# A change to a kernel

A Trainium2 kernel in raw Bass. Each change is traced through the code before it is run; then its result is given, and at the end why.

## The inputs

The reference program's inputs, by name, type and shape:

~~~text
L0_attn_x: float32 [2, 1024, 128]
L0_attn_time_maa_x: float32 [128]
L0_attn_time_maa: float32 [4, 1, 1, 128]
L0_attn_maa_w1: float32 [128, 128]
L0_attn_maa_w2: float32 [4, 32, 128]
L0_attn_decay_w1: float32 [64, 128]
L0_attn_decay_w2: float32 [64, 128]
L0_attn_aaa_w1: float32 [16, 128]
L0_attn_aaa_w2: float32 [16, 128]
L0_attn_kkk_w1: float32 [16, 128]
L0_attn_kkk_w2: float32 [16, 128]
L0_attn_gate_w1: float32 [128, 128]
L0_attn_gate_w2: float32 [128, 128]
L0_attn_ma_w1: float32 [16, 128]
L0_attn_ma_w2: float32 [16, 128]
L0_attn_mk_w1: float32 [16, 128]
L0_attn_mk_w2: float32 [16, 128]
L0_attn_time_decay: float32 [128]
L0_attn_time_faaaa: float32 [128]
L0_attn_time_aaaaa: float32 [128]
L0_attn_time_misc_a: float32 [128]
L0_attn_time_misc_k: float32 [128]
L0_attn_Wr: float32 [128, 128]
L0_attn_Wk: float32 [128, 128]
L0_attn_Wv: float32 [128, 128]
L0_attn_Wo: float32 [128, 128]
L0_attn_ln_w: float32 [128]
L0_attn_ln_b: float32 [128]
L0_ffn_Wqkv: float32 [6, 128, 3072]
L0_ffn_q_scale: float32 [6, 64]
L0_ffn_k_scale: float32 [6, 64]
L0_ffn_Wo: float32 [6, 1024, 128]
L0_ffn_ln_g: float32 [6, 128]
L0_ffn_ln_b: float32 [6, 128]
L0_ffn_W1: float32 [6, 128, 682]
L0_ffn_b1: float32 [6, 682]
L0_ffn_W2: float32 [6, 341, 128]
L0_ffn_b2: float32 [6, 128]
~~~

## The kernel

This version passes the check below. Parts that the changes do not touch are left out, as marked.

~~~python
from collections import namedtuple
from contextlib import ExitStack
import numpy as np
import concourse.bass as bass
from concourse import mybir
from concourse.bass import ds
F32 = mybir.dt.float32
BF16 = mybir.dt.bfloat16
ALU = mybir.AluOpType
ACT = mybir.ActivationFunctionType
AX = mybir.AxisListType.X
P = 128
B, T, C = 2, 1024, 128
N = B * T
HEADS, HS = 16, 8
GROUP = 512
GROUPS = N // GROUP
CHUNK = 32
CHUNKS = N // CHUNK
SEQ_CHUNKS = T // CHUNK
Y_EPS, NORM_FLOOR, LN_EPS = 0.00064, 1e-12, 1e-5
DEPTH, DH, WINDOW = 6, 64, 32
AH = 16
INNER = AH * DH
PAIRS = AH // 2
FF = int(C * 4 * 2 / 3)
FF_PARTS = [(at, min(P, FF - at)) for at in range(0, FF, P)]
BLOCKS = N // P
SEQ_BLOCKS = T // P
# ... lines 30 to 33 left out
class Signal:
    def __init__(self, signals, name, per=1, credit=0):
        self.sem, self.per, self.credit = signals.semaphore(name), per, credit
    def after(self, turn, part=None):
        return (turn + self.credit) * self.per + (self.per if part is None else part)
class PhaseSignals(ExitStack):
# ... lines 40 to 42 left out
    def semaphore(self, name):
# ... lines 44 to 46 left out
        sem = self.semaphore(name)
# ... lines 48 to 65 left out
V_MAAX, V_MAA, V_DECAY, V_AAAAA, V_MISCA, V_MISCK, V_FAAAA, V_LNW, V_LNB, V_ONE, V_YEPS, V_LNEPS, V_FLOOR, V_NFLOOR, V_NAAAAA = \
# ... lines 67 to 70 left out
def build_projections(nc, a, t, loads, banks, v_dram, v_rep, xx, mix):
    with PhaseSignals(nc) as sems, ExitStack() as ctx:
        def sig(name, **kw):
            return Signal(sems, name, **kw)
# ... lines 75 to 87 left out
        xm_made = [sig(f"xm_made{g}") for g in range(4)]
# ... lines 89 to 117 left out
        def cols(tile, j):
# ... lines 119 to 226 left out
        def _(act):
# ... lines 228 to 239 left out
            for name, j in order:
                if name in ("a", "g2"):
                    act.wait_ge(done[name].sem, j + 1)
                if name == "a":
# ... lines 244 to 246 left out
                    nc.scalar.activation(unheld[:, g_of[j]], bank("a", j)[:, :], ACT.Sigmoid, scale=-1.0,
                                         bias=vecs[:, V_NAAAAA:V_NAAAAA + 1]).then_inc(a_made.sem, 1)
# ... lines 249 to 260 left out
                for out, (r0, r1), func, column in outs:
                    bias = 0.0 if column is None else vecs[r0:r1, column:column + 1]
                    nc.scalar.activation(out[r0:r1, cols(out, j)], bank(name, j)[r0:r1, :], func, bias=bias).then_inc(made.sem, 1)
def build_steps(nc, a, sems, ctx, t, banks, v_dram, v_rep, state, y, zy, x_mid, x):
    def sig(name, **kw):
        return Signal(sems, name, **kw)
    def sb(name, shape):
        return ctx.enter_context(nc.sbuf_tensor(name, shape, F32))
    W = HS * CHUNKS
    RATE = float(np.exp(-0.5))
# ... lines 271 to 295 left out
    EIGHT, QUAD, HEADS_IN = 8, 32, 4
# ... lines 297 to 316 left out
        sig(n) for n in ("stat_made", "mv_made", "ln_log", "ln_made", "normed", "mid_turned", "x_copied"))
    U_BANKS, Y_BANKS, S_BANKS = (banks[0], banks[1]), (banks[2], banks[3]), (banks[4], banks[5])
# ... lines 319 to 321 left out
    O_BANKS = CHAIN_BANKS
    PART_BANKS, CENTRE_BANKS, VAR_BANKS = (banks[7], banks[4], banks[0], banks[5]), (banks[2], banks[0]), (banks[3], banks[7])
# ... lines 324 to 349 left out
    def sync(sp):
        for j in range(1, GROUPS):
            if j >= 2:
                sp.wait_ge(vk_added.sem, STEPS * (j - 1))
            for h in range(HEADS):
                part = slice(HS * h, HS * (h + 1))
# ... lines 356 to 361 left out
    def scalar(act):
# ... lines 363 to 387 left out
        def decays(j):
            nc.scalar.activation(decay[:, CHUNKS + GROUP * j:CHUNKS + GROUP * (j + 1)], t["w"][:, g_of[j]], ACT.Exp,
                                 scale=-RATE).then_inc(decay_made.sem, 1)
# ... lines 391 to 420 left out
        def shift_bonus(j):
            act.wait_ge(bonus_made.sem, GROUPS)
            out = bonus[:, g_of[j]]
            nc.scalar.activation(out, out, ACT.Identity, bias=vecs[:, V_LNB:V_LNB + 1]).then_inc(bonus_shifted.sem, 1)
# ... lines 425 to 427 left out
        def inverse_y(j):
            act.wait_ge(var_product.sem, place(j) + 1)
            nc.scalar.activation(ysq[:, g_of[j]], VAR_BANKS[place(j) % 2][:, :], ACT.Ln, scale=1.0 / HS,
                                 bias=vecs[:, V_YEPS:V_YEPS + 1]).then_inc(y_log.sem, 1)
            act.wait_ge(y_log.sem, place(j) + 1)
            nc.scalar.activation(ysq[:, g_of[j]], ysq[:, g_of[j]], ACT.Exp, scale=-0.5).then_inc(y_recip.sem, 1)
        def inverse_ln(j):
            var = ln_mv[:, PER * j:PER * (j + 1), 1]
            act.wait_ge(mv_made.sem, PER * (place(j) + 1))
            nc.scalar.activation(var, var, ACT.Ln, bias=vecs[:, V_LNEPS:V_LNEPS + 1]).then_inc(ln_log.sem, 1)
            act.wait_ge(ln_log.sem, place(j) + 1)
            nc.scalar.activation(var, var, ACT.Exp, scale=-0.5).then_inc(ln_made.sem, 1)
        def copy_x(j):
# ... lines 441 to 443 left out
            for part, at in ((slice(0, 64), t0), (slice(64, P), t0 + 1)):
                nc.scalar.activation(x[part, s, at:at + GROUP], CENTRE_BANKS[place(j) % 2][part, :], ACT.Copy).then_inc(x_copied.sem, 1)
# ... lines 446 to 485 left out
    def vector(dve):
        nc.vector.memset(decay[:, 0:CHUNKS], 1.0).then_inc(edged.sem, 1)
        nc.vector.tensor_scalar(bonus_ones[:, :], t["headones"][:, :], vecs[:, V_FAAAA:V_FAAAA + 1], None, ALU.mult).then_inc(constants_made.sem, 1)
        nc.vector.scalar_tensor_tensor(out=head_centring[:, :], in0=t["headones"][:, :], scalar=-1.0 / HS, in1=t["ident"][:, :],
                                       op0=ALU.mult, op1=ALU.add).then_inc(constants_made.sem, 1)
        nc.vector.tensor_copy(rows(S_BANKS[1][:, :]), t["rowmask"][:, :].unsqueeze(2).to_broadcast([P, HS, CHUNKS])).then_inc(s_set.sem, 1)
        def soft_sum(j):
            dve.wait_ge(z_log.sem, j + 1)
            dve.wait_ge(z_relu.sem, j + 1)
            nc.vector.tensor_tensor(Z_BANK[:, :], Z_BANK[:, :], relu_z[:, :], ALU.add).then_inc(soft.sem, 1)
        def soft_gate(j):
            dve.wait_ge(soft.sem, soft.after(j, 1))
            nc.vector.scalar_tensor_tensor(out=Z_BANK[:, :], in0=Z_BANK[:, :], scalar=0.5, in1=t["mk"][:, g_of[j]],
                                           op0=ALU.add, op1=ALU.mult).then_inc(soft.sem, 1)
        def soft_growth(j):
            dve.wait_ge(soft.sem, soft.after(j, 2))
            nc.vector.scalar_tensor_tensor(out=Z_BANK[:, :], in0=t["w"][:, g_of[j]], scalar=RATE, in1=Z_BANK[:, :],
                                           op0=ALU.mult, op1=ALU.subtract).then_inc(soft.sem, 1)
        def unit_kk(j):
            dve.wait_ge(kk_norm.sem, j + 1)
            nc.vector.tensor_tensor(KK_BANK[:, :], KK_BANK[:, :], t["kkraw"][:, g_of[j]], ALU.mult).then_inc(kk_unit.sem, 1)
        def gated_kk(j):
# ... lines 508 to 510 left out
            nc.vector.tensor_tensor(ka[:, :], KK_BANK[:, :], t["a"][:, g_of[j]], ALU.mult).then_inc(kk_gated.sem, 1)
        def steps_a(j):
# ... lines 513 to 516 left out
            nc.vector.tensor_tensor(a_step[:, g_of[j]], KK_BANK[:, :], decay[:, g_of[j]], ALU.mult).then_inc(a_made.sem, 1)
        def steps_k(j):
            dve.wait_ge(gain_made.sem, j + 1)
            nc.vector.tensor_tensor(k_step[:, g_of[j]], Z_BANK[:, :], t["k"][:, g_of[j]], ALU.mult).then_inc(k_made.sem, 1)
        def steps_b(j):
            dve.wait_ge(growth_made.sem, j + 1)
            dve.wait_ge(kk_gated.sem, j + 1)
            nc.vector.scalar_tensor_tensor(out=b_step[:, g_of[j]], in0=Z_BANK[:, :], scalar=-1.0, in1=ka[:, :],
                                           op0=ALU.mult, op1=ALU.mult).then_inc(b_made.sem, 1)
        def steps_r(j):
            dve.wait_ge(decay_again.sem, j + 1)
            nc.vector.tensor_tensor(r_step[:, g_of[j]], Z_BANK[:, :], t["r"][:, g_of[j]], ALU.mult).then_inc(r_made.sem, 1)
        def times_a(p, l):
# ... lines 530 to 536 left out
            nc.vector.tensor_tensor(rows(m[:, p, :]), rows(S_BANKS[p][:, :]), step(a_step, l), ALU.mult).then_inc(s_a[p].sem, 1)
        def times_b(p, l):
            dve.wait_ge(u_product[p].sem, l + p)
            dve.wait_ge(b_made.sem, l // STEPS + 1)
            nc.vector.tensor_tensor(rows(ub[:, p, :]), rows(U_BANKS[p][:, :]), step(b_step, l), ALU.mult).then_inc(ub_made[p].sem, 1)
        def renew0(l):
            if l:
                dve.wait_ge(vk_added.sem, l + 1)
                dve.wait_ge(s_copied.sem, l)
                nc.vector.tensor_tensor(S_BANKS[0][:, :], S_BANKS[0][:, :], ubvk[:, :], ALU.add).then_inc(s_new[0].sem, 1)
# ... lines 547 to 549 left out
        def renew1(l):
            dve.wait_ge(ub_made[1].sem, l + 1)
            nc.vector.tensor_tensor(S_BANKS[1][:, :], S_BANKS[1][:, :], ub[:, 1, :], ALU.add).then_inc(s_new[1].sem, 1)
        def times_r(l):
# ... lines 554 to 557 left out
            nc.vector.tensor_tensor(m2[:, l % 2, :, 1, :], rows(S_BANKS[1][:, :]), step(r_step, l), ALU.mult).then_inc(s_r[1].sem, 1)
# ... lines 559 to 570 left out
        def end_g():
            dve.wait_ge(s_new[1].sem, CHUNK)
            dve.wait_ge(ub_made[0].sem, CHUNK - 1)
            nc.vector.tensor_tensor(rows(G_BANK[:, :]), rows(S_BANKS[1][:, :]), last, ALU.mult).then_inc(g_set.sem, 1)
        def spread_g_first(s):
# ... lines 576 to 579 left out
            nc.vector.tensor_tensor(by_heads(spread[:, cs, :]), in_heads(g, EIGHT), head_mask(EIGHT), ALU.mult).then_inc(g_spread_first.sem, 1)
# ... lines 581 to 588 left out
        def end_h():
            dve.wait_ge(s_copied.sem, CHUNK)
            dve.wait_ge(s_new[0].sem, CHUNK)
            nc.vector.tensor_tensor(rows(state[:, 0, :]), rows(S_BANKS[0][:, :]), last, ALU.mult).then_inc(ended.sem, 1)
# ... lines 593 to 615 left out
        def next_start(n):
            for s in range(B):
# ... lines 618 to 621 left out
                nc.vector.tensor_tensor(start[:, c + 1, :], CHAIN_BANKS[s][:, 0:HS], H[:, c, :], ALU.add).then_inc(started.sem, 1)
        def whole_y(j):
            dve.wait_ge(y_part.sem, place(j) + 1)
            nc.vector.tensor_tensor(y[:, g_of[j]], PART_BANKS[j][:, :], y[:, g_of[j]], ALU.add).then_inc(y_full.sem, 1)
        def unit_y(j):
            dve.wait_ge(y_recip.sem, place(j) + 1)
            nc.vector.scalar_tensor_tensor(out=yc[:, g_of[j]], in0=CENTRE_BANKS[place(j) % 2][:, :], scalar=vecs[:, V_LNW:V_LNW + 1],
                                           in1=ysq[:, g_of[j]], op0=ALU.mult, op1=ALU.mult).then_inc(y_unit.sem, 1)
        def gate_y(j):
# ... lines 631 to 633 left out
            nc.vector.tensor_tensor(y_j, y_j, bonus[:, g_of[j]], ALU.add).then_inc(y_biased.sem, 1)
            dve.wait_ge(y_biased.sem, place(j) + 1)
            nc.vector.tensor_tensor(y_j, y_j, t["g"][:, g_of[j]], ALU.mult).then_inc(y_gated.sem, 1)
        def add_x(j):
# ... lines 638 to 640 left out
            nc.vector.tensor_tensor(x_j, O_BANKS[place(j) % 2][:, :].rearrange("p (n c) -> p n c", c=C), x_j, ALU.add).then_inc(summed.sem, 1)
# ... lines 642 to 647 left out
        def norm_x(j):
            dve.wait_ge(ln_made.sem, place(j) + 1)
            for n in range(PER * j, PER * (j + 1)):
                nc.vector.tensor_scalar(x_mid[:, n, :], x_tok[:, n, :], ln_mv[:, n, 0:1], ln_mv[:, n, 1:2],
                                        ALU.subtract, ALU.mult).then_inc(normed.sem, 1)
# ... lines 653 to 681 left out
    def gpsimd(pool):
        def times_k(l):
# ... lines 684 to 687 left out
            nc.gpsimd.tensor_tensor(out=vk_of(l), in0=vk_of(l), in1=step(k_step, l), op=ALU.mult).then_inc(vk_made.sem, 1)
        def add_vk(l):
# ... lines 690 to 693 left out
            nc.gpsimd.tensor_tensor(out=rows(ubvk[:, :]), in0=rows(ub[:, 0, :]), in1=vk_of(l), op=ALU.add).then_inc(vk_added.sem, 1)
        def times_r(l):
# ... lines 696 to 699 left out
            nc.gpsimd.tensor_tensor(out=m2[:, l % 2, :, 0, :], in0=rows(s_copy[:, l % 2, :]), in1=step(r_step, l), op=ALU.mult).then_inc(s_r[0].sem, 1)
        def r_times_k(j):
            pool.wait_ge(r_made.sem, j + 1)
            nc.gpsimd.tensor_tensor(out=rk[:, g_of[j]], in0=r_step[:, g_of[j]], in1=k_step[:, g_of[j]], op=ALU.mult).then_inc(rk_made.sem, 1)
# ... lines 704 to 716 left out
        def spread_g(e, s):
# ... lines 718 to 720 left out
            nc.gpsimd.tensor_tensor(out=by_heads(spread[:, cs, :]), in0=in_heads(g, EIGHT), in1=head_mask(EIGHT), op=ALU.mult).then_inc(g_spread.sem, 1)
        def spread_start(c0, c1):
# ... lines 723 to 725 left out
            for s in range(B):
# ... lines 727 to 729 left out
                nc.gpsimd.tensor_tensor(out=by_heads(spread[:, cs, :]), in0=in_heads(start[:, cs, :], c1 - c0), in1=head_mask(c1 - c0),
                                        op=ALU.mult).then_inc(start_spread.sem, 1)
        def make_bonus(j):
            pool.wait_ge(rk_read.sem, j + 1)
            pool.wait_ge(ub_made[1].sem, CHUNK)
            nc.gpsimd.tensor_tensor(out=by_token(bonus, j), in0=by_step(rk[:, g_of[j]]), in1=by_step(t["v"][:, g_of[j]]),
                                    op=ALU.mult).then_inc(bonus_made.sem, 1)
# ... lines 737 to 748 left out
    def tensor(pe):
# ... lines 750 to 790 left out
        def last_y(i):
# ... lines 792 to 795 left out
            mm = nc.tensor.matmul(Y_BANKS[(CHUNK - 1) % 2][:, 0:2 * CHUNKS], t["collect"][:, P * i:P * (i + 1)],
                                  m2[:, (CHUNK - 1) % 2, i, :, :].rearrange("p s c -> p (s c)"), start=(i == 0), stop=(i == HS - 1))
            if i == HS - 1:
                mm.then_inc(y_product.sem, 1)
        def quads(out, left, right, cols):
            for q in range(P // QUAD):
                part = slice(QUAD * q, QUAD * (q + 1))
                mm = nc.tensor.matmul(out[part, cols], left[part], right[part], start=True, stop=True, skip_group_check=True)
            return mm
        def chain(n):
            for s in range(B):
# ... lines 807 to 815 left out
                quads(CHAIN_BANKS[s], prop[:, c, :], start[:, c, :], slice(0, HS)).then_inc(chain_product.sem, 1)
        def part_of_starts(c0, c1):
            for n in range(c0, c1):
                for s in range(B):
# ... lines 820 to 827 left out
                    mm = quads(PART_BANKS[j], spread[:, SEQ_CHUNKS * s + n, :], zy[:, s, CHUNK * n:CHUNK * (n + 1)], slice(at, at + CHUNK))
                    if n % (SEQ_CHUNKS // 2) == SEQ_CHUNKS // 2 - 1:
                        mm.then_inc(y_part.sem, 1)
# ... lines 831 to 842 left out
        def project(j):
# ... lines 844 to 848 left out
            for i, n in enumerate(range(PER * j, PER * (j + 1))):
                mm = nc.tensor.matmul(O_BANKS[place(j) % 2][:, C * i:C * (i + 1)], yc[:, P * n:P * (n + 1)], t["w_o"][:, :], start=True, stop=True)
            mm.then_inc(o_product.sem, 1)
        def turn_x(j):
# ... lines 853 to 855 left out
            for i, n in enumerate(range(PER * j, PER * (j + 1))):
# ... lines 857 to 895 left out
PAIR = 2
BLOCK_PAIRS = BLOCKS // PAIR
PT = PAIR * P
RING = WINDOW + PAIR * P
V_SLOTS = 4
QUARTERS = PAIRS // 2
LAYER_WIDTHS = (("wqkv", 3 * INNER), ("wo", INNER), ("w1", 2 * FF), ("w2", len(FF_PARTS) * C), ("qk_gain", 4 * DH))
def build_stream(nc, a, sems, ctx, banks, x, x_mid, early, mixed, out):
    def sb(name, shape, dt=F32):
        return ctx.enter_context(nc.sbuf_tensor(name, list(shape), dt))
    def sig(name, per=1, credit=2):
        return Signal(sems, name, per, credit)
    def two(name, shape):
        return [sb(f"{name}{u}", shape) for u in range(2)]
    ident, masks_f, spread_f, norm_gb, eps, b1, b2, tables, spread16, mask16, centring, mean_ones, floor, minus_floor = (
        early[n] for n in ("ident", "mask_f", "spread_f", "norm_gb", "eps", "b1", "b2", "tables", "spread16", "mask16", "centring", "mean_ones",
                           "floor", "minus_floor"))
    xf = sb("xf", (P, N))
    wqkv, wo, w1, w2, qk_gain = ((early[name], sb(f"{name}_1", (P, width))) for name, width in LAYER_WIDTHS)
    gains, v_tok = two("gains", (P, 4, DH)), [sb(f"v_tok{u}", (P, INNER)) for u in range(V_SLOTS)]
    squares = sb("squares", (P, 2 * INNER))
    rot = sb("rot", (P, 3, 2 * INNER))
    turned, qk, rnorm = rot[:, 1, :], (rot[:, 0, :], rot[:, 2, :]), two("rnorm", (P, 2 * AH))
    q_T, k_T = sb("q_T", (P, PAIRS, P)), sb("k_T", (P, PAIRS, RING))
    v_shift = two("v_shift", (P, INNER))
    probs, p_T = two("probs", (P, PAIRS, 2, DH)), two("p_T", (P, 2, AH, WINDOW))
    p_blocks = sb("p_blocks", (P, 2, AH, WINDOW))
# ... lines 923 to 929 stand in the diff
    LAYER_LOADS = 5
    w_loaded = sig("w_loaded", per=16 * LAYER_LOADS, credit=0)
    cleared = sig("cleared", credit=0)
    CLEARED = 2
    cleared_early = sig("cleared_early", credit=0)
    CLEARED_EARLY = 3
    x_ready = sig("x_ready", per=2, credit=BLOCK_PAIRS)
    gains_made = sig("gains_made")
    qk_product, v_product, squared = sig("qk_product", per=4), sig("st_v_product", per=2), sig("squared", per=4)
    rotated, rot_added, ss_made, above_floor = sig("rotated", per=4), sig("rot_added", per=4), sig("ss_made", per=2), sig("above_floor")
    rnorm_log, rnorm_made, qk_made, v_read = sig("rnorm_log"), sig("rnorm_made"), sig("qk_made", per=2), sig("v_read", per=2)
    v_placed, p_placed = sig("v_placed", per=2 * 16), sig("p_placed", per=2 * WINDOWS * 16)
    q_turned, qT_made, k_turned, kT_made, halo_made = sig("q_turned", per=2), sig("qT_made", per=2), sig("k_turned", per=2), sig("kT_made", per=2), sig("halo_made")
    s_product, peak_made, shifted, exp_made = sig("s_product"), sig("peak_made", per=2), sig("shifted", per=2), sig("exp_made")
    total_made, p_normed, p_turned = sig("total_made", per=2), sig("p_normed"), sig("p_turned")
# ... lines 945 to 951 stand in the diff
    QK_BANKS = Q_BANKS + K_BANKS
    S_BANKS, T_BANKS = (banks[4], banks[5]), (banks[6], banks[7])
    LAST = STREAM - 1
    LAST_PAIR = LAST // PAIR
    LAST_S_BANKS, BESIDE_FF_BANK, FINAL_BANKS = (banks[0], banks[1]), banks[2], S_BANKS
    FINAL_PARTS = ((0, 4), (4, 8), (8, 12), (12, 14), (14, 16))
    final_stats, final_mv = sb("fi_stats", (P, BLOCKS, 6)), sb("fi_mv", (P, BLOCKS, 2))
    f_turned, f_added, f_counted, f_gathered, f_log, f_inverted, f_normed, f_stored = (
        sig(n, credit=0) for n in ("fi_turned", "fi_added", "fi_counted", "fi_gathered", "fi_log", "fi_inverted", "fi_normed", "fi_stored"))
# ... lines 961 to 964 left out
    def ff_bank(m):
        return BESIDE_FF_BANK if m == LAST_PAIR - 1 else FF_BANK
    def layer_cols(tile, n, width, at=0, size=None):
        return tile[(n // BLOCKS) % 2][:, at:at + (width if size is None else size)]
# ... lines 969 to 973 left out
    def halves(buf, m):
        s, t0 = (PAIR * m % BLOCKS) // SEQ_BLOCKS, P * (PAIR * m % SEQ_BLOCKS)
        return [(slice(0, 64), buf[0:64, s, t0:t0 + PT]), (slice(64, P), buf[64:P, s, t0 + 1:t0 + 1 + PT])]
    def ring_at(n):
        return WINDOW + P * (n % 2)
    def stream(turn):
        for n in range(STREAM):
# ... lines 981 to 983 left out
            def pair(lag, stage, *which):
                if 0 <= n - lag < STREAM and (n - lag) % PAIR == PAIR - 1:
                    stage((n - lag) // PAIR, *which)
            turn(at, pair)
    def load_layer(sp, layer, slot):
        for tile, name, width in ((wqkv, "wqkv", 3 * INNER), (wo, "wo", INNER), (w1, "w1", 2 * FF), (w2, "w2", len(FF_PARTS) * C)):
            sp.dma_start(tile[slot][:, :], a[name][ds(layer, 1), :, :].rearrange("l p n -> p (l n)")).then_inc(w_loaded.sem, 16)
        sp.dma_start(qk_gain[slot][:, :], a["qk_gain"][ds(layer, 1), :].to_broadcast([P, 4 * DH])).then_inc(w_loaded.sem, 16)
    def load_early(sp):
        for tile, name in ((ident, "ident"), (masks_f, "mask"), (spread_f, "mask_spread"), (norm_gb, "norm_gb"), (eps, "eps"), (b1, "b1"), (b2, "b2")):
            sp.dma_start(tile[:, :], a[name]).then_inc(const_loaded.sem, 16)
        for h in range(2):
            part = slice(SEQ_BLOCKS // 2 * h, SEQ_BLOCKS // 2 * (h + 1))
            sp.dma_start(tables[:, part, :], a["tables"][:, part, :]).then_inc(const_loaded.sem, 16)
        load_layer(sp, 0, 0)
    def sync(sp):
# ... lines 1000 to 1006 left out
        def place_p(n):
            sp.wait_ge(p_turned.sem, p_turned.after(n))
            sp.wait_ge(o_product.sem, o_product.after(n - 2))
            sp.wait_ge(p_placed.sem, p_placed.after(n - 1))
            for w in range(WINDOWS):
                for half in range(2):
                    row = DH * (w // 2) + WINDOW * half
                    sp.dma_start(p_T[n % 2][row:row + WINDOW, w % 2, :, :], p_blocks[WINDOW * w:WINDOW * (w + 1), half, :, :]).then_inc(p_placed.sem, 16)
# ... lines 1015 to 1019 left out
        for s in (v_placed, p_placed):
            sp.sem_inc(s.sem, s.credit * s.per)
# ... lines 1022 to 1026 left out
        for layer in range(1, DEPTH - 1):
            for n in range(EARLY):
                place(layer * BLOCKS + n)
            sp.wait_ge(x_ready.sem, x_ready.after(layer * BLOCK_PAIRS - 1))
            sp.wait_ge(w_loaded.sem, w_loaded.after(layer))
            load_layer(sp, layer + 1, (layer + 1) % 2)
            for n in range(EARLY, BLOCKS):
                place(layer * BLOCKS + n)
        for n in range(BLOCKS - 1):
            place((DEPTH - 1) * BLOCKS + n)
# ... lines 1037 to 1047 left out
    def gpsimd(pool):
        for s in (gains_made, rot_added, qk_made, halo_made, p_normed):
            pool.sem_inc(s.sem, s.credit * s.per)
# ... lines 1051 to 1056 left out
        def table_gains(n):
            pool.wait_ge(w_loaded.sem, w_loaded.after(n // BLOCKS))
            pool.wait_ge(rotated.sem, rotated.after(n - 2))
            nc.gpsimd.tensor_tensor(out=gains[n % 2][:, :, :].rearrange("p f d -> p (f d)"),
                                    in0=tables[:, ds(n % SEQ_BLOCKS, 1), :].rearrange("p n c -> p (n c)"),
                                    in1=layer_cols(qk_gain, n, 4 * DH), op=ALU.mult).then_inc(gains_made.sem, 1)
        def add_turned(n, i):
            part = slice(INNER * i, INNER * (i + 1))
            pool.wait_ge(rotated.sem, rotated.after(n, 2 * (i + 1)))
            half = DH // 2
            for f in range(2):
                to, frm = slice(half * f, half * (f + 1)), slice(half * (1 - f), half * (2 - f))
                out = by_head(qk[n % 2][:, part])[:, :, to]
                nc.gpsimd.tensor_tensor(out=out, in0=out, in1=by_head(turned[:, part])[:, :, frm], op=ALU.add).then_inc(rot_added.sem, 1)
        def unit(n, i):
            u, half = n % 2, slice(INNER * i, INNER * (i + 1))
            pool.wait_ge(rnorm_made.sem, rnorm_made.after(n))
            pool.wait_ge(rot_added.sem, rot_added.after(n, 2 * (i + 1)))
            nc.gpsimd.tensor_tensor(out=by_head(qk[u][:, half]), in0=by_head(qk[u][:, half]),
                                    in1=rnorm[u][:, AH * i:AH * (i + 1)].unsqueeze(2).to_broadcast([P, AH, DH]),
                                    op=ALU.mult).then_inc(qk_made.sem, 1)
# ... lines 1078 to 1085 left out
        def unit_probs(n):
            u = n % 2
            pr = probs[u][:, :, :, :].rearrange("p a b d -> p (a b) d")
            pool.wait_ge(total_made.sem, total_made.after(n))
            nc.gpsimd.tensor_tensor(out=pr, in0=pr, in1=total[u][:, :].unsqueeze(2).to_broadcast([P, AH, DH]),
                                    op=ALU.mult).then_inc(p_normed.sem, 1)
        def turn(at, pair):
# ... lines 1093 to 1105 left out
    def tensor(pe):
        for s in (qk_product, v_product, q_turned, k_turned, s_product, o_product, y_product, cent_product,
                  var_product, gate_product, a_product, y2_product):
            pe.sem_inc(s.sem, s.credit * s.per)
# ... lines 1110 to 1112 left out
        def project_qk(n, i):
            if i == 0:
                pe.wait_ge(x_ready.sem, x_ready.after(n // PAIR - BLOCK_PAIRS))
                pe.wait_ge(w_loaded.sem, w_loaded.after(n // BLOCKS))
                pe.wait_ge(rotated.sem, rotated.after(n - 1))
# ... lines 1118 to 1121 left out
            if i == 3:
                pe.wait_ge(rotated.sem, rotated.after(n, 1))
            nc.tensor.matmul(QK_BANKS[i][:, :], shifted_tokens(x, n, P), layer_cols(wqkv, n, 3 * INNER, 512 * i, 512),
                             start=True, stop=True).then_inc(qk_product.sem, 1)
        def project_v(n, i):
            pe.wait_ge(rotated.sem, rotated.after(n, 2 + i))
            nc.tensor.matmul(V_BANKS[i][:, :], shifted_tokens(x, n, P), layer_cols(wqkv, n, 3 * INNER, 2 * INNER + 512 * i, 512),
                             start=True, stop=True).then_inc(v_product.sem, 1)
        def transposes(outs, turned, source, read, n):
            for i in range(PAIRS):
                if i % 4 == 0:
                    pe.wait_ge(read.sem, read.after(n, i // 4 + 1))
                mm = nc.tensor.transpose(outs[i // 4][:, P * (i % 4):P * (i % 4 + 1)], source[:, P * i:P * (i + 1)], ident[:, :])
                if i % 4 == 3:
                    mm.then_inc(turned.sem, 1)
        def turn_q(n):
            pe.wait_ge(qk_made.sem, qk_made.after(n, 1))
            if n == LAST:
                pe.wait_ge(rotated.sem, rotated.after(n))
# ... lines 1141 to 1146 left out
        def masks(n):
            mask = mask16[:, ds(0 if n % SEQ_BLOCKS == 0 else 1, 1), :]
            for p in range(2):
                rows = slice(DH * p, DH * (p + 1))
# ... lines 1151 to 1153 left out
        def scores(n, q):
# ... lines 1155 to 1157 left out
            for a_ in (2 * q, 2 * q + 1):
                for w in range(WINDOWS):
                    for p in range(2):
                        at, rows = WINDOW * w, slice(DH * p, DH * (p + 1))
                        keys = ring_at(n) - WINDOW + at
                        mm = nc.tensor.matmul(s_banks(n)[p][at:at + WINDOW, 2 * WINDOW * a_:2 * WINDOW * (a_ + 1)],
                                              q_T[rows, a_, at:at + WINDOW], k_T[rows, a_, keys:keys + 2 * WINDOW],
                                              start=False, stop=True, skip_group_check=True)
            if q == QUARTERS - 1:
                mm.then_inc(s_product.sem, 1)
        def outputs(n, q):
            if q == 0:
                if n < LAST - 1:
                    pe.wait_ge(shifted.sem, shifted.after(n + 1))
                elif n == LAST - 1:
                    pe.wait_ge(kT_made.sem, kT_made.after(LAST))
                else:
                    pe.wait_ge(shifted.sem, shifted.after(n))
                pe.wait_ge(v_read.sem, v_read.after(n))
                pe.wait_ge(v_placed.sem, v_placed.after(n))
                pe.wait_ge(p_placed.sem, p_placed.after(n))
            for a_ in (2 * q, 2 * q + 1):
                for turn_ in range(2):
                    v = v_tok[n % V_SLOTS] if turn_ else v_shift[n % 2]
                    for g in range(2):
                        for p in range(2):
                            rows, head = slice(DH * g, DH * (g + 1)), 2 * a_ + p
                            at = DH * a_ + WINDOW * turn_
                            mm = nc.tensor.matmul(o_banks(n)[g][DH * p:DH * (p + 1), at:at + WINDOW], v[rows, DH * head:DH * (head + 1)],
# ... lines 1187 to 1192 stand in the diff
                pe.wait_ge(oT_made.sem, oT_made.after(n + 1))
                if m == LAST_PAIR - 1:
                    pe.wait_ge(v_read.sem, v_read.after(LAST))
                elif m == LAST_PAIR:
# ... lines 1197 to 1202 stand in the diff
            if h == 1:
                mm.then_inc(y_product.sem, 1)
        def centres(m):
            pe.wait_ge(xm_made.sem, xm_made.after(m))
            nc.tensor.matmul(ff_bank(m)[:, 0:PT], centring[:, :], shifted_tokens(xm, PAIR * m, PT), start=True, stop=True).then_inc(cent_product.sem, 1)
        def variances(m):
            pe.wait_ge(cent_squared.sem, cent_squared.after(m))
            nc.tensor.matmul(ff_bank(m)[:, PT:2 * PT], mean_ones[:, :], cent_sq[:, :], start=True, stop=True).then_inc(var_product.sem, 1)
        def up(m, parts, at, made):
            for j, i in enumerate(parts):
                f0, size = FF_PARTS[i]
                mm = nc.tensor.matmul(ff_bank(m)[0:size, PT * j:PT * (j + 1)], layer_cols(w1, PAIR * m, 2 * FF, at + f0, size), xn_T[:, :],
                                      start=True, stop=True)
            mm.then_inc(made.sem, 1)
        def up_gate_full(m):
            pe.wait_ge(xnT_made.sem, xnT_made.after(m))
            up(m, (0, 1), FF, gate_product)
        def up_gate_tail(m):
            pe.wait_ge(gate_made.sem, gate_made.after(m, 2))
            up(m, (2,), FF, gate_product)
        def up_a_full(m):
            pe.wait_ge(gate_made.sem, gate_made.after(m))
            up(m, (0, 1), 0, a_product)
        def up_a_tail(m):
            pe.wait_ge(ff_made.sem, ff_made.after(m, 2))
            up(m, (2,), 0, a_product)
        def down(m):
            pe.wait_ge(ff_made.sem, ff_made.after(m))
            for i, (_, size) in enumerate(FF_PARTS):
                w = layer_cols(w2, PAIR * m, len(FF_PARTS) * C, C * i, C)
                mm = nc.tensor.matmul(ff_bank(m)[:, 0:PT], w[0:size], ff_T[0:size, i, :], start=(i == 0), stop=(i == len(FF_PARTS) - 1))
            mm.then_inc(y2_product.sem, 1)
        def turn(at, pair):
            at(1, project_v, 1)
            at(2, turn_k)
            pair(6, up_gate_tail)
            at(2, turn_q)
            at(0, project_qk, 0)
            pair(6, up_a_full)
            pair(5, variances)
            at(0, project_qk, 1)
            pair(6, up_a_tail)
# ... lines 1245 to 1250 left out
            pair(5, up_gate_full)
            pair(6, down)
            at(0, project_qk, 3)
            at(0, project_v, 0)
            pair(4, project_o, 0)
            pair(4, project_o, 1)
# ... lines 1257 to 1260 left out
            pair(4, centres)
        stream(turn)
        def final_turn(part):
            n0, n1 = FINAL_PARTS[part]
            pe.wait_ge(oT_made.sem, oT_made.after(LAST - 1))
            if part >= 2:
                pe.wait_ge(f_added.sem, part - 1)
            pe.wait_ge(x_ready.sem, x_ready.after((DEPTH - 1) * BLOCK_PAIRS + n1 // PAIR - 1))
            for n in range(n0, n1):
                mm = nc.tensor.transpose(FINAL_BANKS[part % 2][:, C * (n - n0):C * (n - n0 + 1)], xf[:, P * n:P * (n + 1)], ident[:, :])
            mm.then_inc(f_turned.sem, 1)
# ... lines 1272 to 1305 left out
        variances(m)
        up_a_tail(m - 1)
        final_turn(2)
        down(m - 1)
        up_gate_full(m)
        up_gate_tail(m)
        up_a_full(m)
        final_turn(3)
        up_a_tail(m)
        down(m)
# ... lines 1316 to 1322 stand in the diff
        act.wait_ge(cleared_early.sem, CLEARED_EARLY)
        act.wait_ge(*mixed)
        def square(n, i):
            act.wait_ge(ss_made.sem, ss_made.after(n - 1, i // 2 + 1))
            act.wait_ge(qk_product.sem, qk_product.after(n, i + 1))
            nc.scalar.activation(squares[:, 512 * i:512 * (i + 1)], QK_BANKS[i][:, :], ACT.Square).then_inc(squared.sem, 1)
        def inverse_norms(n):
            r = rnorm[n % 2][:, :]
            act.wait_ge(ss_made.sem, ss_made.after(n))
            nc.scalar.activation(r, r, ACT.Relu, bias=minus_floor[:, :]).then_inc(above_floor.sem, 1)
            act.wait_ge(above_floor.sem, above_floor.after(n))
            nc.scalar.activation(r, r, ACT.Ln, bias=floor[:, :]).then_inc(rnorm_log.sem, 1)
            act.wait_ge(rnorm_log.sem, rnorm_log.after(n))
            nc.scalar.activation(r, r, ACT.Exp, scale=-0.5).then_inc(rnorm_made.sem, 1)
# ... lines 1337 to 1352 left out
        def exponent(n):
            act.wait_ge(shifted.sem, shifted.after(n))
            pr = probs[n % 2][:, :, :, :].rearrange("p a b d -> p (a b d)")
            nc.scalar.activation(pr, pr, ACT.Exp, scale=QK_SCALE).then_inc(exp_made.sem, 1)
        def read_o(n):
            act.wait_ge(y_product.sem, y_product.after(n // PAIR - 1))
            act.wait_ge(o_product.sem, o_product.after(n))
            at = P * (n % PAIR)
            for g in range(2):
                nc.scalar.activation(o_T[:, :, at + DH * g:at + DH * (g + 1)], o_banks(n)[g][:, :].rearrange("p (a t) -> p a t", t=DH),
                                     ACT.Copy).then_inc(oT_made.sem, 1)
        def square_cent(m):
            act.wait_ge(cent_product.sem, cent_product.after(m))
            act.wait_ge(var_product.sem, var_product.after(m - 1))
# ... lines 1367 to 1388 stand in the diff
        def gelu_tail(m):
            gelu(m, 2)
        def logs_and_exps(m):
            nc.scalar.preload_act_table_set("natural_log_exp_and_others")
        def turn(at, pair):
            at(2, read_k)
            pair(6, gelu_tail)
            at(2, read_q)
            at(1, read_v, 1)
            at(0, square, 0)
            pair(5, inverse_sigma)
# ... lines 1400 to 1406 stand in the diff
            pair(5, gelu_full)
            at(3, read_o)
            pair(4, square_cent)
            at(0, read_v, 0)
        stream(turn)
        def final_inverse(part, n0, n1):
            var = final_mv[:, n0:n1, 1]
            act.wait_ge(f_gathered.sem, n1)
            nc.scalar.activation(var, var, ACT.Ln, bias=eps[:, :]).then_inc(f_log.sem, 1)
            act.wait_ge(f_log.sem, part + 1)
            nc.scalar.activation(var, var, ACT.Exp, scale=-0.5).then_inc(f_inverted.sem, 1)
        m = LAST_PAIR
        inverse_norms(LAST)
        read_v(LAST, 1)
# ... lines 1421 to 1427 stand in the diff
        gelu_full(m - 2)
        gelu_tail(m - 2)
        logs_and_exps(m - 2)
        read_o(LAST - 2)
# ... lines 1432 to 1438 stand in the diff
        gelu_tail(m - 1)
        logs_and_exps(m - 1)
# ... lines 1441 to 1447 stand in the diff
        final_inverse(1, 12, 14)
        final_inverse(2, 14, 16)
    def vector(dve):
        for tile, value in ((mean_ones, 1.0 / C), (floor, NORM_FLOOR ** 2), (minus_floor, -NORM_FLOOR ** 2)):
            nc.vector.memset(tile[:, :], value).then_inc(cleared_early.sem, 1)
# ... lines 1453 to 1459 stand in the diff
        dve.wait_ge(cleared_early.sem, CLEARED_EARLY)
        def rotate(n, i):
            u = n % 2
            dve.wait_ge(squared.sem, squared.after(n, i + 1))
            if i == 0:
                dve.wait_ge(gains_made.sem, gains_made.after(n))
                dve.wait_ge(q_turned.sem, q_turned.after(n - 2))
            if i == 2:
                dve.wait_ge(k_turned.sem, k_turned.after(n - 2))
            if i % 2 == 0:
                dve.wait_ge(rot_added.sem, rot_added.after(n - 1, 2 * (i // 2 + 1)))
            cols, src = slice(512 * i, 512 * (i + 1)), by_head(QK_BANKS[i][:, :])
            both = rot[:, u:u + 2, cols].rearrange("p f (h d) -> p f h d", d=DH)
            pair_of_gains = gains[u][:, 2 * (i // 2):2 * (i // 2) + 2, :]
            nc.vector.tensor_tensor(both, src.unsqueeze(1).to_broadcast([P, 2, 8, DH]), pair_of_gains.unsqueeze(2).to_broadcast([P, 2, 8, DH]),
                                    ALU.mult).then_inc(rotated.sem, 1)
        def norms(n, h):
            dve.wait_ge(squared.sem, squared.after(n, 2 * h + 2))
            dve.wait_ge(qk_made.sem, qk_made.after(n - 2))
            nc.vector.reduce_sum(rnorm[n % 2][:, AH * h:AH * (h + 1)], by_head(squares[:, INNER * h:INNER * (h + 1)]), AX).then_inc(ss_made.sem, 1)
        def peaks(n):
            dve.wait_ge(s_product.sem, s_product.after(n))
            for p in range(2):
                s = s_banks(n)[p][:, :].rearrange("p (a k) -> p a k", a=PAIRS)
                nc.vector.reduce_max(peak[n % 2][:, p, :], s, AX).then_inc(peak_made.sem, 1)
        def shifts(n):
            dve.wait_ge(p_turned.sem, p_turned.after(n - 2))
            for p in range(2):
                s = s_banks(n)[p][:, :].rearrange("p (a k) -> p a k", a=PAIRS)
                dve.wait_ge(peak_made.sem, peak_made.after(n, p + 1))
                nc.vector.tensor_tensor(probs[n % 2][:, :, p, :], s, peak[n % 2][:, p, :].unsqueeze(2).to_broadcast([P, PAIRS, DH]),
                                        ALU.subtract).then_inc(shifted.sem, 1)
        def totals(n):
            u = n % 2
            dve.wait_ge(exp_made.sem, exp_made.after(n))
            dve.wait_ge(p_normed.sem, p_normed.after(n - 2))
            nc.vector.reduce_sum(total[u][:, :], probs[u][:, :, :, :].rearrange("p a b d -> p (a b) d"), AX).then_inc(total_made.sem, 1)
            dve.wait_ge(total_made.sem, total_made.after(n, 1))
            nc.vector.reciprocal(total[u][:, :], total[u][:, :]).then_inc(total_made.sem, 1)
        def turn_p(n):
# ... lines 1500 to 1520 stand in the diff
            gated(m, 1)
        def gated_tail(m):
            gated(m, 2)
        def add_ffn(m):
            layer = m // BLOCK_PAIRS
            dve.wait_ge(y2_product.sem, y2_product.after(m))
            if layer < DEPTH - 1:
                outs = [to for _, to in halves(x, m)]
            else:
                t0 = PT * (m % BLOCK_PAIRS)
                outs = [xf[0:64, t0:t0 + PT], xf[64:P, t0:t0 + PT]]
            for to, (rows, mid) in zip(outs, halves(xm, m)):
                nc.vector.scalar_tensor_tensor(out=to, in0=ff_bank(m)[rows, 0:PT], scalar=b2[rows, layer:layer + 1], in1=mid,
                                               op0=ALU.add, op1=ALU.add).then_inc(x_ready.sem, 1)
        def turn(at, pair):
            at(3, turn_p)
            pair(6, gated_full)
            at(0, rotate, 0)
            pair(5, norm_x)
            pair(6, gated_tail)
# ... lines 1541 to 1543 left out
            pair(6, add_ffn)
# ... lines 1545 to 1548 left out
            pair(4, add_attention)
            at(0, norms, 1)
        stream(turn)
        def final_add(part):
            n0, n1 = FINAL_PARTS[part]
            dve.wait_ge(f_turned.sem, part + 1)
            nc.vector.tensor_tensor(x_mid[:, n0:n1, :], FINAL_BANKS[part % 2][:, 0:C * (n1 - n0)].rearrange("p (n c) -> p n c", c=C),
                                    x_mid[:, n0:n1, :], ALU.add).then_inc(f_added.sem, 1)
            dve.wait_ge(f_added.sem, part + 1)
# ... lines 1558 to 1562 left out
        def final_norm(part, n0, n1):
            dve.wait_ge(f_inverted.sem, part + 1)
            for n in range(n0, n1):
                nc.vector.tensor_scalar(x_mid[:, n, :], x_mid[:, n, :], final_mv[:, n, 0:1], final_mv[:, n, 1:2],
                                        ALU.subtract, ALU.mult).then_inc(f_normed.sem, 1)
# ... lines 1568 to 1600 left out
def early_tiles(sb):
    e = {"ident": sb("st_ident", (P, P)), "mask_f": sb("masks_f", (P, 2 * 2 * WINDOW)), "spread_f": sb("mask_spread_f", (P, P)),
         "norm_gb": sb("norm_gb", (P, 2 * DEPTH)), "eps": sb("eps", (P, 1)), "b1": sb("b1", (P, DEPTH * 2 * len(FF_PARTS))), "b2": sb("b2", (P, DEPTH)),
         "tables": sb("tables", (P, SEQ_BLOCKS, 4 * DH)), "spread16": sb("mask_spread16", (P, P), BF16), "mask16": sb("mask16", (P, 2, 2 * WINDOW), BF16),
         "centring": sb("centring", (P, P)), "mean_ones": sb("mean_ones", (P, P)), "floor": sb("norm_floor", (P, 1)), "minus_floor": sb("norm_minus_floor", (P, 1))}
    for name, width in LAYER_WIDTHS:
        e[name] = sb(f"{name}_0", (P, width))
    return e
def build_program(nc, a, out):
    with ExitStack() as ctx:
        def sb(name, shape, dt=F32):
            return ctx.enter_context(nc.sbuf_tensor(name, list(shape), dt))
        banks = [ctx.enter_context(nc.psum_tensor(f"bank{i}", [P, GROUP], F32)) for i in range(8)]
        x_mid, x = sb("x_mid", (P, BLOCKS, C)), sb("x", (P, B, T + 1))
        early = early_tiles(sb)
# ... lines 1616 to 1652 left out
def layouts(L):
# ... lines 1654 to 1664 left out
    for col, name in ((V_DECAY, "time_decay"), (V_AAAAA, "time_aaaaa"), (V_MISCA, "time_misc_a"), (V_MISCK, "time_misc_k"),
                      (V_FAAAA, "time_faaaa"), (V_LNW, "ln_w"), (V_LNB, "ln_b")):
        vecs[:, col] = asn("L0_attn_" + name)
# ... lines 1668 to 1694 left out
def stream_layouts(L):
# ... lines 1696 to 1700 left out
    wo = asn("Wo").reshape(DEPTH, PAIRS, P, C).transpose(0, 2, 1, 3)
    out["wo"] = np.ascontiguousarray(wo.reshape(DEPTH, P, INNER))
    out["w1"] = np.ascontiguousarray(asn("W1"))
# ... lines 1704 to 1706 left out
    b1 = np.zeros((DEPTH, 2, len(FF_PARTS) * P), f)
# ... lines 1708 to 1716 left out
    scale = base[None, :] ** ((np.arange(T, dtype=f) - T // 2) / f(WINDOW // 2))[:, None]
    cos, sin = np.cos(freqs), np.sin(freqs)
    parts = []
# ... lines 1720 to 1744 left out
~~~

## The check

Each version is built for the chip and then run in the instruction-level simulator with its race detector on. The run must end, and the outputs must be finite and agree with the reference within bounds. A version can fail by a data race, a semaphore race, a deadlock, NaN or inf, wrong values, a read of memory that it has not written, or a refusal by the build. The simulator fills memory that was never written with NaN and refuses most reads of bytes that still belong to an earlier tile. The race detector takes semaphore waits and drains, with what follows from them, as order. Queue order serves between TensorE's matmuls and transposes, except in the row-tile case below; on another engine it does not order a compute instruction's write after an earlier compute instruction's read, whatever the distance. It also counts as data races, when nothing orders them, two engines on one PSUM bank and 32-partition quadrant, reads included; two matmuls from different row tiles of one tiling mode into one bank and quadrant; and two Pool instructions in which different Q7 cores both read or both write the same 16 partitions, the cores being counted from each operand's start partition. A wait on an engine's compute instruction covers its earlier compute instructions. Most reads of SBUF or PSUM bytes last written under another tensor's name are refused, padding included.

## Change 1, to the kernel above

~~~diff
--- before.py
+++ after.py
@@ -923,7 +923,8 @@
     o_T = sb("o_T", (P, PAIRS, PT))
     peak, total = two("peak", (P, 2, PAIRS)), two("total", (P, AH))
     xm = sb("xm", (P, B, T + 1))
-    cent_sq, rstd, xn, xn_T = (sb(n, (P, PT)) for n in ("cent_sq", "rstd", "xn", "xn_T"))
+    cent_sq, rstd, xn_T = (sb(n, (P, PT)) for n in ("cent_sq", "rstd", "xn_T"))
+    b1_shifted = two("b1_shifted", (P, 2 * len(FF_PARTS)))
     gate_T, ff_T = sb("gate_T", (P, len(FF_PARTS), PT)), sb("ff_T", (P, len(FF_PARTS), PT))
     CONSTS = 9
     const_loaded, masks_made = sig("const_loaded", credit=0), sig("masks_made", credit=0)
@@ -945,7 +946,8 @@
     o_product, oT_made = sig("st_o_product", credit=V_SLOTS), sig("oT_made", per=2)
     y_product, xm_made, cent_product = sig("st_y_product"), sig("xm_made", per=2), sig("cent_product")
     cent_squared, var_product, var_log, rstd_made = sig("cent_squared"), sig("st_var_product"), sig("var_log"), sig("rstd_made")
-    x_normed, xnT_made = sig("x_normed"), sig("xnT_made")
+    xnT_made = sig("xnT_made")
+    b1_made = sig("b1_made", credit=0)
     gate_product, gate_made, a_product = sig("up_gate_product", per=2), sig("gate_made", per=3), sig("up_a_product", per=2)
     ff_made, y2_product = sig("ff_made", per=3), sig("y2_product")
     Q_BANKS, K_BANKS, V_BANKS, FF_BANK = (banks[1], banks[2]), (banks[0], banks[1]), (banks[2], banks[0]), banks[3]
@@ -1187,6 +1189,13 @@
                                                   p_T[n % 2][rows, turn_, head, :], start=True, stop=True, skip_group_check=True)
             if q == QUARTERS - 1:
                 mm.then_inc(o_product.sem, 1)
+        def shift_up(m):
+            layer = m // BLOCK_PAIRS
+            for i, (f0, size) in enumerate(FF_PARTS):
+                for half in range(2):
+                    nc.tensor.matmul(FF_BANK[0:size, PT + len(FF_PARTS) * half + i:PT + len(FF_PARTS) * half + i + 1],
+                                     layer_cols(w1, PAIR * m, 2 * FF, FF * half + f0, size),
+                                     norm_gb[:, layer + DEPTH:layer + DEPTH + 1], start=True, stop=True)
         def project_o(m, h):
             n = PAIR * m
             if h == 0:
@@ -1197,6 +1206,8 @@
                     pe.wait_ge(x_ready.sem, x_ready.after(m - 2))
                 else:
                     pe.wait_ge(x_ready.sem, x_ready.after(m - 1))
+            if h == 0 and m % BLOCK_PAIRS == 0:
+                shift_up(m)
             for i in range(PAIRS // 2 * h, PAIRS // 2 * (h + 1)):
                 mm = nc.tensor.matmul(ff_bank(m)[:, 0:PT], layer_cols(wo, n, INNER, C * i, C), o_T[:, i, :],
                                       start=(i == 0), stop=(i == PAIRS - 1))
@@ -1316,7 +1327,7 @@
         final_turn(4)
     def scalar(act):
         for s in (squared, above_floor, rnorm_log, rnorm_made, v_read, qT_made, kT_made, exp_made, oT_made,
-                  cent_squared, var_log, rstd_made, xnT_made, gate_made):
+                  cent_squared, var_log, rstd_made, gate_made):
             act.sem_inc(s.sem, s.credit * s.per)
         act.wait_ge(const_loaded.sem, 16 * CONSTS)
         act.wait_ge(cleared.sem, CLEARED)
@@ -1367,22 +1378,17 @@
             nc.scalar.activation(cent_sq[:, :], ff_bank(m)[:, 0:PT], ACT.Square).then_inc(cent_squared.sem, 1)
         def inverse_sigma(m):
             act.wait_ge(var_product.sem, var_product.after(m))
-            act.wait_ge(x_normed.sem, x_normed.after(m - 1))
+            act.wait_ge(xnT_made.sem, xnT_made.after(m - 1))
             nc.scalar.activation(rstd[:, :], ff_bank(m)[:, PT:2 * PT], ACT.Ln, bias=eps[:, :]).then_inc(var_log.sem, 1)
             act.wait_ge(var_log.sem, var_log.after(m))
             nc.scalar.activation(rstd[:, :], rstd[:, :], ACT.Exp, scale=-0.5).then_inc(rstd_made.sem, 1)
-        def affine(m):
-            act.wait_ge(x_normed.sem, x_normed.after(m))
-            act.wait_ge(a_product.sem, a_product.after(m - 1))
-            layer = m // BLOCK_PAIRS
-            nc.scalar.activation(xn_T[:, :], xn[:, :], ACT.Identity, scale=norm_gb[:, layer:layer + 1],
-                                 bias=norm_gb[:, layer + DEPTH:layer + DEPTH + 1]).then_inc(xnT_made.sem, 1)
         def gelu(m, i):
-            size, col = FF_PARTS[i][1], (m // BLOCK_PAIRS) * 2 * len(FF_PARTS) + len(FF_PARTS) + i
+            size, layer, col = FF_PARTS[i][1], m // BLOCK_PAIRS, len(FF_PARTS) + i
+            act.wait_ge(b1_made.sem, layer + 1)
             act.wait_ge(gate_product.sem, gate_product.after(m, 1 + i // 2))
             act.wait_ge(ff_made.sem, ff_made.after(m - 1))
             nc.scalar.activation(gate_T[0:size, i, :], ff_bank(m)[0:size, PT * (i % 2):PT * (i % 2 + 1)], ACT.Gelu,
-                                 bias=b1[0:size, col:col + 1]).then_inc(gate_made.sem, 1)
+                                 bias=b1_shifted[layer % 2][0:size, col:col + 1]).then_inc(gate_made.sem, 1)
         def gelu_full(m):
             gelu(m, 0)
             gelu(m, 1)
@@ -1400,7 +1406,6 @@
             pair(6, logs_and_exps)
             at(0, square, 1)
             at(1, inverse_norms)
-            pair(5, affine)
             at(0, square, 2)
             at(0, square, 3)
             at(2, exponent)
@@ -1421,7 +1426,6 @@
         read_k(LAST - 1)
         read_q(LAST - 1)
         inverse_sigma(m - 2)
-        affine(m - 2)
         read_q(LAST)
         exponent(LAST - 1)
         read_k(LAST)
@@ -1432,7 +1436,6 @@
         exponent(LAST)
         square_cent(m - 1)
         inverse_sigma(m - 1)
-        affine(m - 1)
         read_o(LAST - 1)
         read_o(LAST)
         gelu_full(m - 1)
@@ -1441,7 +1444,6 @@
         square_cent(m)
         inverse_sigma(m)
         final_inverse(0, 0, 12)
-        affine(m)
         gelu_full(m)
         gelu_tail(m)
         logs_and_exps(m)
@@ -1453,7 +1455,7 @@
         dve.wait_ge(*mixed)
         for tile in (xm[64:P, :, 0:1], v_tok[V_SLOTS - 1][P - WINDOW:P, :]):
             nc.vector.memset(tile, 0.0).then_inc(cleared.sem, 1)
-        for s in (x_ready, rotated, ss_made, peak_made, shifted, total_made, p_turned, xm_made, x_normed, ff_made):
+        for s in (x_ready, rotated, ss_made, peak_made, shifted, total_made, p_turned, xm_made, xnT_made, ff_made):
             dve.sem_inc(s.sem, s.credit * s.per)
         dve.wait_ge(const_loaded.sem, 16 * CONSTS)
         dve.wait_ge(cleared.sem, CLEARED)
@@ -1500,21 +1502,34 @@
             dve.wait_ge(p_normed.sem, p_normed.after(n))
             dve.wait_ge(p_placed.sem, p_placed.after(n - 1))
             nc.vector.transpose(p_blocks[:, :, :, :], probs[n % 2][:, :, :, :].rearrange("t a p (g k) -> t g (a p) k", k=WINDOW)).then_inc(p_turned.sem, 1)
+        def shift_b1(layer):
+            cols = 2 * len(FF_PARTS)
+            for size, parts in ((P, (0, 1)), (FF_PARTS[-1][1], (2,))):
+                for half in range(2):
+                    part = slice(len(FF_PARTS) * half + parts[0], len(FF_PARTS) * half + parts[-1] + 1)
+                    add = nc.vector.tensor_tensor(b1_shifted[layer % 2][0:size, part], FF_BANK[0:size, PT:PT + cols][:, part],
+                                                  b1[0:size, cols * layer:cols * (layer + 1)][:, part], ALU.add)
+            add.then_inc(b1_made.sem, 1)
         def add_attention(m):
             dve.wait_ge(y_product.sem, y_product.after(m))
+            if m % BLOCK_PAIRS == 0:
+                shift_b1(m // BLOCK_PAIRS)
             for (rows, to), (_, old) in zip(halves(xm, m), halves(x, m)):
                 nc.vector.tensor_tensor(to, ff_bank(m)[rows, 0:PT], old, ALU.add).then_inc(xm_made.sem, 1)
         def norm_x(m):
             dve.wait_ge(rstd_made.sem, rstd_made.after(m))
-            dve.wait_ge(xnT_made.sem, xnT_made.after(m - 1))
-            nc.vector.tensor_tensor(xn[:, :], ff_bank(m)[:, 0:PT], rstd[:, :], ALU.mult).then_inc(x_normed.sem, 1)
+            dve.wait_ge(a_product.sem, a_product.after(m - 1))
+            layer = m // BLOCK_PAIRS
+            nc.vector.scalar_tensor_tensor(out=xn_T[:, :], in0=ff_bank(m)[:, 0:PT], scalar=norm_gb[:, layer:layer + 1], in1=rstd[:, :],
+                                           op0=ALU.mult, op1=ALU.mult).then_inc(xnT_made.sem, 1)
         def gated(m, i):
-            size, col = FF_PARTS[i][1], (m // BLOCK_PAIRS) * 2 * len(FF_PARTS) + i
+            size, layer = FF_PARTS[i][1], m // BLOCK_PAIRS
+            dve.wait_ge(b1_made.sem, layer + 1)
             dve.wait_ge(a_product.sem, a_product.after(m, 1 + i // 2))
             dve.wait_ge(gate_made.sem, gate_made.after(m, i + 1))
             dve.wait_ge(y2_product.sem, y2_product.after(m - 1))
             nc.vector.scalar_tensor_tensor(out=ff_T[0:size, i, :], in0=ff_bank(m)[0:size, PT * (i % 2):PT * (i % 2 + 1)],
-                                           scalar=b1[0:size, col:col + 1], in1=gate_T[0:size, i, :],
+                                           scalar=b1_shifted[layer % 2][0:size, i:i + 1], in1=gate_T[0:size, i, :],
                                            op0=ALU.add, op1=ALU.mult).then_inc(ff_made.sem, 1)
         def gated_full(m):
             gated(m, 0)
~~~

### Trace

1. The hunks in order.
- Tiles: `xn` goes; two SBUF tiles `b1_shifted` of shape (128, 6) come, since FF = 341 and `FF_PARTS` has sizes 128, 128, 85.
- Signals: `x_normed` goes; `b1_made` (per 1, credit 0) comes.
- `shift_up`: six one-column matmuls into `FF_BANK` (bank 3), columns PT+0 to PT+5 = 256 to 261, reading `w1` and `norm_gb`.
- `project_o`: calls `shift_up(m)` at `h == 0` when `m % 8 == 0`.
- ScalarE credits: `xnT_made` leaves the list.
- `inverse_sigma` waits on `xnT_made`; `affine` goes; `gelu` waits on `b1_made` and reads `b1_shifted`.
- Four hunks remove the calls of `affine`.
- VectorE credits: `xnT_made` replaces `x_normed`.
- `shift_b1` is added and called from `add_attention`; `norm_x` writes `xn_T` itself; `gated` reads `b1_shifted`.

2. Algebra. Before, the gate was `W1ᵀ(g·x̂ + b) + b1`. Now `xn_T = (cent·g)·rstd`, and the bias is `W1ᵀb + b1`. The matmul has lhsT `w1[:, FF*half+f0 : +size]` (128 by size) and rhs `norm_gb[:, layer+6]` (128 by 1), so the output is size by 1. The bank column is `3*half + i`. The old `gelu` read `b1` column `6*layer + 3 + i` with `up(..., FF, ...)`, which is half 1; the old `gated` read `6*layer + i`, half 0. `shift_b1` adds `b1[:, 6*layer : 6*layer+6][:, part]` to the same `part` of the bank. The indices match on both sides.

3. Bank and slot. `shift_up` runs for m = 0, 8, 16, 24, 32, 40. With 6 layers of 16 blocks `LAST_PAIR` is 47 (the definition of `STREAM` is left out), so `ff_bank(m)` differs from `FF_BANK` only at m = 46. The weight slot `(2m // 16) % 2` equals `layer % 2`.

4. Can `shift_up(m)` hit a live bank 3? It stands after `pe.wait_ge(x_ready.sem, x_ready.after(m - 1))`. `x_ready` is raised by `add_ffn(m-1)`, which waited on `y2_product(m-1)`, which followed `ff_made` and `gate_made` of m−1. Every earlier VectorE and ScalarE access to bank 3 lies behind that wait, the same one that guards the `wo` matmuls into the bank. For m = 0 the credit meets the wait, and the earlier phase is ordered by TensorE lines 1110 to 1112, which are left out.

5. Written-bits. Each matmul has `start=True`. The Trainium skill, "PSUM — Partial Sum Buffer", states that such a matmul clears bits and not data over the bank and the quadrants written. All six come before the `wo` group, whose `i == 0` has `start=True`, so no open group is cut. Columns 256 to 261 keep their data while the group writes columns 0 to 255. All have K = 128, so no second row tile is involved.

6. Are the operands loaded? `w1` of layer L: `project_qk(16L, 0)` waits `w_loaded.after(L)`, and `project_o(8L)` is issued at turn 16L+5, later on the same queue. For `norm_gb`, TensorE has waited on `oT_made.after(n + 1)`, raised by ScalarE after `act.wait_ge(const_loaded.sem, 16 * CONSTS)`. The reload of that `w1` slot waits `x_ready.after((L+1)*8 - 1)`, far behind the read.

7. `shift_b1` reads bank 3 after `y_product.after(m)`, raised by the last `wo` matmul, and matmuls complete in program order. Parts are [0:2] and [3:5] on 128 rows, then [2:3] and [5:6] on 85 rows, exactly what `shift_up` wrote. One input is PSUM, one SBUF, both from partition 0. The next TensorE writes are `centres(m)`, behind `xm_made.after(m)`, and `variances(m)` behind that; `xm_made` is raised by later VectorE instructions, which cover the four adds. ScalarE next touches the bank in `square_cent(m)`, behind `cent_product`. No two engines meet on the bank here.

8. `b1_shifted` hazards. `b1_made` rises once per layer, on the last add, which covers the three before it. `gelu` and `gated` wait for `layer + 1` and read `[0:size]` of a column written to that size. Overwrite: layer 2 writes slot 0 at m = 16, last read by `gelu(7, ·)` and `gated(7, ·)`. The chain `gelu(7)`, `gate_made`, `gated(7)`, `ff_made`, `down(7)`, `add_ffn(7)`, `x_ready`, TensorE, `y_product(16)` orders it. An increment for layer L+1 also follows `x_ready(8L+7)`, hence every wait of layer L on both engines.

9. Counts of `xnT_made`. Credit 2, per 1, so `after(m) = m + 3`. VectorE adds 2, then one per `norm_x`: after `norm_x(0)` the value is 3, as `up_gate_full(0)` needs. `inverse_sigma(0)` waits for 2, `inverse_sigma(47)` for 49, the value after `norm_x(46)`. These are the numbers `x_normed` had. Can `norm_x(m+1)` raise it past TensorE's wait? It waits `a_product.after(m)`, raised after `up_gate_full(m)` passed its wait. It also waits `rstd_made(m+1)`, behind ScalarE's wait for `after(m)`.

10. Waits that leave with `affine`. First, `a_product.after(m - 1)` guarded the rewrite of `xn_T`; `norm_x` now holds it, and (m−1+2)·2+2 covers both `up_a` parts, the last readers. Second, `x_normed.after(m)` put ScalarE behind `norm_x(m)`. ScalarE's next bank access is `gelu(m, 0)`, behind `gate_product`, behind `xnT_made.after(m)` on TensorE. `up_gate_full(m)` overwrites the columns that `norm_x(m)` and the `Ln` of `inverse_sigma(m)` read; both are behind `xnT_made(m)` through `rstd_made`. The wait dropped from `norm_x` guarded only `xn`, which is gone.

11. Deadlock in the stream. Pair m has its last block at 2m+1, so lag 4, 5, 6 fall at turns 2m+5, 2m+6, 2m+7. `norm_x(m)` at turn 2m+6 needs `up_a_tail(m-1)` from turn 2m+5, which needs only `gated_full(m-1)` from turn 2m+5 on VectorE. `gelu_full(m)` at 2m+6 and `gated` at 2m+7 need `shift_b1` from turn 2m+5 or earlier, which needs only `y_product`. No cycle forms.

12. Deadlock in the tail. VectorE's tail (1568 to 1600) and part of TensorE's (1272 to 1305) are left out. The printed TensorE order is `variances(m)`, `up_a_tail(m - 1)`, `final_turn(2)`, `down(m - 1)`, `up_gate_full(m)`. `norm_x(47)` now needs `up_a_tail(46)`, which needs `ff_made.after(46, 2)` from `gated_full(46)`. A hang needs `norm_x(47)` to stand before `gated_full(46)` on VectorE. On ScalarE `inverse_sigma(m)` stands after `gelu_tail(m - 1)`, and `variances(47)`, which `norm_x(47)` already needed, sits directly before `up_a_tail(46)`; nothing printed shows the inverted order. In the tail pairs 46 and 47 use banks 2 and 3, and `b1_made` is already 6.

13. Operands. `scalar_tensor_tensor` in `norm_x` has one PSUM tensor input, an SBUF pointer scalar and an SBUF `in1`, all from partition 0. The one-column fp32 matmul output starts at byte 1024 + 4k of the bank, aligned, within one bank; the Trainium skill does not say that a matmul has a lower limit on columns, so legality rests on the bank and alignment rules, which hold. SBUF loses 1024 bytes per partition and gains two tiles of 24.

14. Weighing. No printed line yields a fault. The riskiest new access is `shift_b1` reading bank 3 columns 256 to 261 between TensorE writes, closed before by `dve.wait_ge(y_product.sem, y_product.after(m))` and after by `pe.wait_ge(xm_made.sem, xm_made.after(m))`. Residual risks are the unseen tail order (a hang) and the builder's treatment of one-column fp32 matmuls. The forecast is a pass.

Verdict before the run: it passes the check (chance of passing: 80 in 100).

### Result

The version passed the check. It also gave the right result on a Trainium2 chip.

## Why change 1 passed

A near version failed with a data race:

~~~text
PsumBankConflict: PSUM bank conflict (core 0): DVE READ(bank3) and the earlier PE WRITE(bank3) both use PSUM bank 3, partitions 0-31, and nothing orders them: the earlier instruction is PE instruction #1444 and engine DVE is only synchronized with PE instructions through #1436.
Prior Instruction I-17643 :  PE Matmult out=[dt.float32@bank3_set:[[512, 128], [1, 256]]] in=[dt.float32@o_T_set+1792:[[2048, 128], [1, 256]], dt.float32@wo_0_set+896:[[1024, 128], [1, 128]]] start_tensor_calc=False stop_tensor_calc=True tile_size=(128, 128) tile_position=(0, 0)  update:S[st_y_product]++1
[cut]
~~~

From that version to this one:

~~~diff
--- before.py
+++ after.py
@@ -948,5 +948,5 @@
     cent_squared, var_product, var_log, rstd_made = sig("cent_squared"), sig("st_var_product"), sig("var_log"), sig("rstd_made")
     xnT_made = sig("xnT_made")
-    shift_product, b1_made = sig("shift_product", credit=0), sig("b1_made", credit=0)
+    b1_made = sig("b1_made", credit=0)
     gate_product, gate_made, a_product = sig("up_gate_product", per=2), sig("gate_made", per=3), sig("up_a_product", per=2)
     ff_made, y2_product = sig("ff_made", per=3), sig("y2_product")
@@ -1194,8 +1194,7 @@
             for i, (f0, size) in enumerate(FF_PARTS):
                 for half in range(2):
-                    mm = nc.tensor.matmul(FF_BANK[0:size, PT + len(FF_PARTS) * half + i:PT + len(FF_PARTS) * half + i + 1],
-                                          layer_cols(w1, PAIR * m, 2 * FF, FF * half + f0, size),
-                                          norm_gb[:, layer + DEPTH:layer + DEPTH + 1], start=True, stop=True)
-            mm.then_inc(shift_product.sem, 1)
+                    nc.tensor.matmul(FF_BANK[0:size, PT + len(FF_PARTS) * half + i:PT + len(FF_PARTS) * half + i + 1],
+                                     layer_cols(w1, PAIR * m, 2 * FF, FF * half + f0, size),
+                                     norm_gb[:, layer + DEPTH:layer + DEPTH + 1], start=True, stop=True)
         def project_o(m, h):
             n = PAIR * m
@@ -1506,5 +1505,4 @@
         def shift_b1(layer):
             cols = 2 * len(FF_PARTS)
-            dve.wait_ge(shift_product.sem, layer + 1)
             for size, parts in ((P, (0, 1)), (FF_PARTS[-1][1], (2,))):
                 for half in range(2):
@@ -1514,7 +1512,7 @@
             add.then_inc(b1_made.sem, 1)
         def add_attention(m):
+            dve.wait_ge(y_product.sem, y_product.after(m))
             if m % BLOCK_PAIRS == 0:
                 shift_b1(m // BLOCK_PAIRS)
-            dve.wait_ge(y_product.sem, y_product.after(m))
             for (rows, to), (_, old) in zip(halves(xm, m), halves(x, m)):
                 nc.vector.tensor_tensor(to, ff_bank(m)[rows, 0:PT], old, ALU.add).then_inc(xm_made.sem, 1)
~~~

The most fragile place is `shift_b1`, where VectorE reads bank 3, columns 256 to 261, and `project_o` fills columns 0 to 255 of that bank with eight `wo` matmuls issued straight after `shift_up(m)`. The deciding rule comes from the Trainium skill, "PSUM — Partial Sum Buffer": two engines on one bank and 32-partition quadrant collide even at disjoint columns, so the guard goes by bank and not by address.

The line that holds it is `dve.wait_ge(y_product.sem, y_product.after(m))`, placed ahead of `shift_b1`. The last `wo` matmul raises `y_product`, and matmuls complete in program order, so one wait covers the six shift matmuls and the whole group. `pe.wait_ge(xm_made.sem, xm_made.after(m))` keeps the next writer, `centres(m)`, behind the four adds.

The near version called `shift_b1` before that wait, guarded only by `dve.wait_ge(shift_product.sem, layer + 1)`. Its message shows the gap: VectorE is synchronized through PE instruction #1436, the conflicting write is #1444, and 1444 − 1436 = 8 matches the eight `wo` matmuls. I-17643 is the last one: `wo_0_set+896` is 128·7, `o_T_set+1792` is 256·7, and it updates `st_y_product`. The message is cut before it names the reader, but the diff fixes it: the adds of `shift_b1` are the only VectorE reads of bank 3 whose wait differs between the two versions. The skill page agrees with the message: such an overlap raises `PSUM_COLLISION` and can return wrong data. The near version on a chip: not run.

The trace in hindsight. Step 7 decided it: `shift_b1` reads bank 3 only behind `y_product.after(m)`, and step 14 named that wait as the closing line. Step 11 is right in "`up_a_tail(m-1)` from turn 2m+5" and "`gated_full(m-1)` from turn 2m+5": the last block of pair m−1 is 2m−1, and lag 6 gives 2m+5, so that count holds on recount; the step's "needs only" omits that `gated_full` itself needs `gelu_full(m-1)` of turn 2m+4 and, through `up_a_full(m-1)`, `gelu_tail(m-1)` of turn 2m+5, which forms no cycle. Steps 3, 4 (m = 0) and 12 rested on left-out lines. The pass, with the right result on the chip, settles the tail order and the one-column fp32 matmuls.

To carry over. When a change parks a small result in unused columns of a PSUM bank that TensorE goes on writing, check that the reader's wait covers the last matmul into that bank and quadrant before the read, not merely the matmul that wrote the parked columns.
